# A change to a kernel

A Trainium2 kernel in raw Bass. Each change is traced through the code before it is run; then its result is given, and at the end why.

## The inputs

From the reference program:

~~~python
kernel_name = 'mk_cond_seq_d4_seqx_r4_68aaa9'
~~~

The reference program's inputs, by name, type and shape:

~~~text
x: float32 [16, 256, 256]
cond_256: float32 [16, 64]
fside_BxS_0: float32 [16, 256]
L0_cond_Wd: float32 [128, 256]
L0_cond_bd: float32 [128]
L0_cond_Wu: float32 [256, 128]
L0_cond_bu: float32 [256]
L0_cond_Wdd: float32 [32768, 64]
L0_cond_bdd: float32 [32768]
L0_cond_Wdu: float32 [32768, 64]
L0_cond_bdu: float32 [32768]
L1_cond_weight: float32 [256]
L1_cond_bias: float32 [256]
L1_cond_lin_w: float32 [256, 64]
L1_cond_lin_b: float32 [256]
L2_cond_W_t1: float32 [256, 64]
L2_cond_b_t1: float32 [256]
L2_cond_W_t2: float32 [256, 256]
L2_cond_b_t2: float32 [256]
L2_cond_W_c: float32 [1536, 256]
L2_cond_b_c: float32 [1536]
L2_cond_W_qkv: float32 [768, 256]
L2_cond_b_qkv: float32 [768]
L2_cond_W_o: float32 [256, 256]
L2_cond_b_o: float32 [256]
L2_cond_W_f1: float32 [1024, 256]
L2_cond_b_f1: float32 [1024]
L2_cond_W_f2: float32 [256, 1024]
L2_cond_b_f2: float32 [256]
L3_cond_norm_w: float32 [256, 64]
L3_cond_up_w: float32 [2048, 256]
L3_cond_down_w: float32 [256, 1024]
~~~

## The kernel

This version passes the check below. Parts that the changes do not touch are left out, as marked.

~~~python
from contextlib import ExitStack
import concourse.bass as bass
from concourse import mybir
F32 = mybir.dt.float32
F32R = mybir.dt.float32r
BF16 = mybir.dt.bfloat16
ALU = mybir.AluOpType
ACT = mybir.ActivationFunctionType
AX = mybir.AxisListType
P = 128
NB = 16
L = 256
D = 256
BN = 128
HC = 64
NH = 16
DH = D // NH
FF = 1024
RT = L // P
KT = D // P
FT = FF // P
NCH = 16
CHC = BN * D // NCH
QTS = 4
HALF = 512
DELTA = 0.1
EPS_LN = 1e-5
EPS_RMS = 1e-6
Q_MIN = 1e-5
ROUND = 1.5 * 2.0 ** 23
KQ = 3 * DH
KM = KQ + 2
PE_A = ["down", "up", "ht", "q", "k", "v"]
PE_S = [f"s{u}" for u in range(NH)]
PE_M = [f"m{g}" for g in range(4)]
# ... lines 36 to 46 stand in the diff
DVE_M = [f"{part}{g}" for g in range(4) for part in ("hi", "lo")]
DVE_O = ["rec0", "norm0", "rec1", "norm1"]
DVE_C = ["gate1", "st0", "st1", "ag0", "ag1", "n0", "n1", "gate2"]
DVE_D = ["h0", "h1", "amax0", "step0", "inv0", "back0", "ra0", "rb0",
         "h2", "h3", "amax1", "step1", "inv1", "back1", "ra1", "rb1", "y0", "y1"]
POOL_A = ["xbu", "ve0", "rs0", "w2", "x1", "xr", "ve1", "rs1", "lo"]
POOL_C = ["x2", "xr", "ve", "rs", "lo", "x3"]
POOL_D = ["ve", "rs", "lo"]
def at(steps, name, b):
    return b * len(steps) + (steps.index(name) + 1)
# ... lines 57 to 71 stand in the diff
    "POOL": """
        A.down A.up C.proj C.ln A.lna C.ht A.ln A.ht C.g3 C.xt""".split(),
  },
  "one": {
    "SP": """
        B.m0 A.load B.m1 B.m2 B.m3 A.k""".split(),
    "PE": """
        A.down A.up B.s0 B.s1 B.s2 B.s3 B.m0 B.s4 B.s5 B.s6 B.s7 A.ht B.m1 B.t0 B.s8 B.t1 B.s9 A.q B.t2 B.s10 B.o0 B.t3
        B.s11 B.o1 A.k B.t4 B.m2 B.t5 B.o2 B.s12 B.o3 A.v B.t6 B.o4 B.s13 B.t7 B.o5 B.s14 B.o6 B.o7 B.s15 B.t8 B.m3 B.t9
        B.t10 B.o8 B.t11 B.o9 B.t12 B.o10 B.t13 B.t14 B.o11 B.t15 B.o12 B.o13 B.o14 B.o15""".split(),
    "ACT": """
        A.down A.ht B.t0 B.t1 A.q B.t2 B.t3 B.t4 A.k B.t5 A.v B.t6 B.t7 B.t8 B.t9 B.t10 B.t11 B.t12 B.t13 B.t14 B.t15""".split(),
    "DVE": """
        A.up B.s0 B.s1 A.lna B.s2 B.s3 B.m0 A.ln B.s4 B.s5 A.lnb B.s6 B.s7 B.m1 B.s8 B.s9 B.s10 B.s11 B.m2 A.q B.s12 A.k
        B.s13 B.s14 A.cur B.s15 B.o7 B.m3 B.o15""".split(),
    "POOL": """
        A.down A.up A.lna A.ln A.ht""".split(),
  },
  "two": {
    "SP": """
        C.ot B.m0 A.load B.m1 B.m2 B.m3 A.k""".split(),
    "PE": """
        A.down C.ot A.up C.proj B.s0 B.s1 B.s2 B.s3 B.m0 C.ht B.s4 B.s5 C.f0 B.s6 B.s7 C.f1 C.f2 A.ht B.m1 B.s8 C.f3 B.t0
        B.s9 A.q B.t1 B.t2 B.s10 B.o0 B.t3 B.s11 A.k B.m2 B.t4 B.o1 B.o2 B.o3 B.t5 B.s12 A.v B.t6 B.s13 B.o4 C.g0 B.o5 B.t7
        B.o6 B.s14 B.o7 B.t8 B.s15 C.g1 B.t9 B.m3 B.t10 B.o8 B.o9 C.g2 B.t11 B.t12 B.o10 B.o11 B.t13 C.g3 B.o12 B.o13 B.t14
        B.t15 C.xt B.o14 B.o15""".split(),
    "ACT": """
        A.down C.ot C.ht C.f0 C.f1 A.ht C.f2 C.f3 B.t0 B.t1 B.t2 B.t3 A.q B.t4 A.k B.t5 B.t6 A.v B.t7 B.t8 B.t9 B.t10 B.t11
        B.t12 B.t13 B.t14 B.t15 C.xt""".split(),
    "DVE": """
        A.up C.proj B.s0 B.s1 B.s2 C.ln A.lna B.s3 C.lnb B.m0 A.ln B.s4 B.s5 A.lnb B.s6 B.s7 B.m1 B.s8 B.s9 B.s10 B.s11 B.m2
        A.q A.k B.s12 B.s13 B.s14 A.cur B.o7 B.s15 B.m3 C.g3 B.o15""".split(),
    "POOL": """
        A.down A.up C.proj C.ln A.lna A.ln C.ht A.ht C.g3 C.xt""".split(),
# ... lines 106 to 120 stand in the diff
    "POOL": """
        C.proj C.ln C.ht C.g3 C.xt""".split(),
  },
}
OWN_ORDER = {1: "one", 2: "two", NB: "drain"}
def order(slices, a, b, c, d):
    on = {"A": a, "B": b, "C": c, "D": d}
    out = []
    for name in slices:
        what = name[2:].rstrip("0123456789")
        if on[name[0]]:
            out.append((name[0], what, int(name[2 + len(what):] or 0)))
    return out
def cond_seq_kernel(nc, xT, x, hyper, base, cols, k64, rows, w_qkv, w_o, w_f1, w_f2, w_up, w_down, out,
                    rows_scratch, cur_scratch, qk_scratch):
    ctx = ExitStack()
    with ctx:
        def sb(name, shape, dt):
            return ctx.enter_context(nc.sbuf_tensor(name, shape, dt))
        def sem(name):
            return ctx.enter_context(nc.semaphore(name))
        wqkv_hi = sb("wqkv_hi", [P, KT, 3 * D], F32R)
        wqkv_lo_at = nc.sbuf_base
        wqkv_lo = sb("wqkv_lo", [P, KT, 3 * D], F32R)
        wf1_hi = sb("wf1_hi", [P, KT, FF], F32R)
        wf1_lo_at = nc.sbuf_base
        wf1_lo = sb("wf1_lo", [P, KT, FF], F32R)
        wup_hi = sb("wup_hi", [P, KT, 2 * FF], F32R)
# ... lines 149 to 151 left out
        wf2 = sb("wf2", [P, FT, D], F32)
        wq3 = sb("wq3", [P, FT, D], BF16)
# ... lines 154 to 157 left out
        identb = sb("identb", [P, P], BF16)
# ... lines 159 to 186 left out
        stA = sb("stA", [P, RT, 6], F32)
        mvA = sb("mvA", [P, RT, 2], F32)
        rsA = sb("rsA", [P, 2, RT], F32)
        nmax = sb("nmax", [P, 2, 8], F32)
        m_hi = sb("m_hi", [8, 2, P], F32R)
        m_lo = sb("m_lo", [8, 2, P], F32R)
        Pr = sb("Pr", [P, 3, 2 * L], F32)
        rec = sb("rec", [P, RT, 8], F32)
        o_t = sb("o_t", [P, RT, D], F32)
        oT = sb("oT", [P, KT, L], F32)
        xc = sb("xc", [P, RT, D], F32)
        xcr = sb("xcr", [P, RT, D], F32)
        stC = sb("stC", [P, RT, 6], F32)
        mvC = sb("mvC", [P, RT, 2], F32)
        rsC = sb("rsC", [P, 2, RT], F32)
        hC = sb("hC", [P, KT, L], F32)
        hC_hi = sb("hC_hi", [P, KT, L], F32R)
        hC_lo = sb("hC_lo", [P, KT, L], F32R)
        G = sb("G", [P, FT, L], F32)
        x3 = sb("x3", [P, 2, RT, D], F32)
        hD = sb("hD", [P, KT, L], F32)
        hD_hi = sb("hD_hi", [P, KT, L], F32R)
        hD_lo = sb("hD_lo", [P, KT, L], F32R)
        sq = sb("sq", [P, D], F32)
        gl_at = nc.sbuf_base
        gl = sb("gl", [P, 2, HALF], F32)
        hd = sb("hd", [P, FF], F32)
        ssD = sb("ssD", [P, RT], F32)
# ... lines 215 to 221 stand in the diff
            t = nc.alloc_sbuf_tensor_at(name, shape, dt, offset=stage_at)
            stage_at += 4 * words
            return t
        hyp = staged("hyp", [P, 4, CHC], F32, 4 * CHC)
        gen = staged("gen", [2 * NB, 4, CHC], F32, 4 * CHC)
        wc = staged("wc", [P, KT, 6 * D], F32, KT * 6 * D)
        base_t = staged("base_t", [P, 2, 2, D], F32, 4 * D)
        condbd = staged("condbd", [P, 2 * NB], F32, 2 * NB)
        c64 = staged("c64", [HC, NB + 3 * D], F32, NB + 3 * D)
        wt2 = staged("wt2", [P, KT, D], F32, KT * D)
        side = staged("side", [P, KT, NB], F32, KT * NB)
        zb = staged("zb", [P, 4, KT, NB], F32, 4 * KT * NB)
        s1 = staged("s1", [P, KT, NB], F32, KT * NB)
        s2 = staged("s2", [P, KT, NB], F32, KT * NB)
        assert stage_at <= nc.sbuf_base, (stage_at, nc.sbuf_base)
        row_t = nc.alloc_sbuf_tensor_at("row_t", [NB, 8 * D], F32, offset=wup_lo_at)
        tb = nc.alloc_sbuf_tensor_at("tb", [NB, 8, D], F32, offset=wup_lo_at + 32 * D)
        wqkv_raw = nc.alloc_sbuf_tensor_at("wqkv_raw", [P, KT * 3 * D], F32, offset=wqkv_lo_at)
        wf1_raw = nc.alloc_sbuf_tensor_at("wf1_raw", [P, KT * FF], F32, offset=wf1_lo_at)
        wup_raw = nc.alloc_sbuf_tensor_at("wup_raw", [P, KT * 2 * FF], F32, offset=wup_lo_at)
        wdn_raw = nc.alloc_sbuf_tensor_at("wdn_raw", [P, FT * D], F32, offset=gl_at)
        bank = [ctx.enter_context(nc.psum_tensor(f"bank{i}", [P, HALF], F32)) for i in range(8)]
        F_BANK = [bank[5], bank[1], bank[2], bank[5]]
        S_BANK = [bank[3 * (u % 2)] if u < 8 else bank[0] for u in range(NH)]
        pe_a, pe_s, pe_m, pe_t, pe_o, pe_c, pe_d = (sem(f"pe_{s}") for s in "asmtocd")
        act_a, act_t, act_c, act_d = (sem(f"act_{s}") for s in "atcd")
        dve_a, dve_s, dve_m, dve_o, dve_c, dve_d = (sem(f"dve_{s}") for s in "asmocd")
        pool_a, pool_c, pool_d = (sem(f"pool_{s}") for s in "acd")
        xT_in, x_in, cur_in, tA_in, tC_in = (sem(f"{s}_in") for s in ("xT", "x", "cur", "tA", "tC"))
        qh_out, ql_out, kh_out, kl_out = (sem(f"{s}_out") for s in ("qh", "ql", "kh", "kl"))
# ... lines 252 to 257 stand in the diff
        small_in, k64_in, side_in, row_in, wt2_in, wc_in, cond_in, base_in = (
            sem(f"{s}_in") for s in ("small", "k64", "side", "row", "wt2", "wc", "cond", "base"))
        wqkv_in, wo_in, wf1_in, wup_in, wf2_in, wdn_in = (sem(f"{s}_in") for s in ("wqkv", "wo", "wf1", "wup", "wf2", "wdn"))
        act_w, dve_w, pe_w, prep, zero = sem("act_w"), sem("dve_w"), sem("pe_w"), sem("prep"), sem("zero")
        cur_ready = sem("cur_ready")
        pre_pe, pre_act, ones_set = sem("pre_pe"), sem("pre_act"), sem("ones_set")
        rows_out, cond_clear = sem("rows_out"), sem("cond_clear")
        block = ctx.enter_context(nc.Block())
        PREP = ["z1", "d1", "r1", "s1", "z2a", "z2", "d2", "r2", "s2", "mod", "scale3", "tbl", "a12", "co",
                "tb1", "tb2", "c", "a1co", "a2bf", "w2", "identb"]
        PRE_PE = ["t1", "t2", "mod", "s3", "tb", "a12", "co"]
        ACT_W = ["qkv", "f1", "up"]
        DVE_W = ["base", "qkv", "f1", "up", "wabs", "mean", "inv", "wround", "wclip", "wq"]
        def turns(eng, body, engine, before={}):
            full = ORDERS["full"][engine]
            def alone(t):
                slices = order(ORDERS[OWN_ORDER.get(t, "full")][engine], t < NB, 1 <= t <= NB, 2 <= t <= NB + 1, t >= 3)
                if (t, None) in before:
                    before[t, None]()
                first = 0
                for k, one in enumerate(slices):
                    if (t, one) in before:
                        body(t, t % 2, slices[first:k])
                        before[t, one]()
                        first = k
                body(t, t % 2, slices[first:])
            for t in range(4):
                alone(t)
            with eng.Fori(4, NB - 2, 2) as t:
# ... lines 287 to 290 left out
        def past(eng, sem_, steps, name, b, back):
            if not isinstance(b, int) or b >= back:
                eng.wait_ge(sem_, at(steps, name, b - back))
        @block.sync
        def _(sp):
# ... lines 296 to 322 left out
                    generated(i, s)
            sp.dma_start(base_t[:, :, :, :].rearrange("p a b c -> p (a b c)"), base).then_inc(base_in, 16)
            sp.wait_ge(prep, PREP.index("a2bf") + 1)
            sp.dma_start(rows_scratch, tb[:, 0:5, :]).then_inc(rows_out, 16)
            def load_rows(b):
                sp.dma_start(xT_t[:, :, :], xT[bass.ds(b, 1)].rearrange("o p a b -> (o p) a b")).then_inc(xT_in, 16)
                sp.dma_start(x_t[:, :, :], x[bass.ds(b, 1)].rearrange("o p a b -> (o p) a b")).then_inc(x_in, 16)
            def load_weights(b):
                sp.dma_start(cur[:, :].rearrange("p (s n) -> p s n", s=2),
                             cur_scratch[:, bass.ds(b, 1)].rearrange("s o p n -> (o p) s n")).then_inc(cur_in, 16)
                sp.dma_start(tA[:, :, :].rearrange("p a b -> p (a b)"),
                             rows_scratch[bass.ds(b, 1), 0:2, :].rearrange("o a b -> o (a b)").to_broadcast([P, 2 * D])).then_inc(tA_in, 16)
            load_rows(0)
            for s in range(4):
                generated(NCH // 4 - 1, s)
            sp.wait_ge(rows_out, 16)
            for s in range(4):
                sp.wait_ge(gen_out[s], 16 * (NCH // 4))
            load_weights(0)
            sp.dma_start(wqkv_raw[:, :], w_qkv).then_inc(wqkv_in, 16)
            sp.wait_ge(prep, len(PREP))
            sp.dma_start(wf1_raw[:, :], w_f1).then_inc(wf1_in, 16)
            sp.dma_start(wup_raw[:, :], w_up).then_inc(wup_in, 16)
            def late_weights():
                sp.dma_start(wf2[:, :, :].rearrange("p k n -> p (k n)"), w_f2).then_inc(wf2_in, 16)
                sp.dma_start(wdn_raw[:, :], w_down).then_inc(wdn_in, 16)
            def turn(t, par, slices):
                a, b, c = t, t - 1, t - 2
# ... lines 351 to 356 stand in the diff
                        for parts, ready_hi, ready_lo, outs, w in (
                                ((q_hi, q_lo), "qhi1", "qlo1", (qh_out, ql_out), 0),
                                ((k_hi, k_lo), "khi1", "klo1", (kh_out, kl_out), 2)):
                            sp.wait_ge(act_a, at(ACT_A, ready_hi, a))
                            sp.dma_start(qk_scratch[w], parts[0][:, :, :].rearrange("p a b -> p (a b)").bitcast(F32)).then_inc(outs[0], 16)
                            sp.wait_ge(dve_a, at(DVE_A, ready_lo, a))
                            sp.dma_start(qk_scratch[w + 1], parts[1][:, :, :].rearrange("p a b -> p (a b)").bitcast(F32)).then_inc(outs[1], 16)
                        for outs, dst, srcs, arrived in (((qh_out, ql_out), Qp, (0, 0, 1), qp_in), ((kh_out, kl_out), Kp, (2, 3, 2), kp_in)):
                            sp.wait_ge(outs[0], 16 * a + 16)
                            sp.wait_ge(outs[1], 16 * a + 16)
                            if not isinstance(a, int) or a >= 2:
                                sp.wait_ge(pe_t, at(PE_T, "t15", a - 2))
                            for half in range(2):
                                for r, w in enumerate(srcs):
                                    sp.dma_start(
                                        dst[64 * half + DH * r:64 * half + DH * (r + 1), par, :, :].rearrange("d (j c) n -> d j (c n)", j=4).bitcast(F32),
                                        qk_scratch[w, 64 * half:64 * half + 64, :].rearrange("(j d) n -> d j n", j=4)).then_inc(arrived, 16)
                    elif (stage, what) == ("B", "m"):
                        sp.wait_ge(dve_m, at(DVE_M, f"lo{n}", b))
                        for half in range(2):
                            for row, part in ((KQ, m_hi), (KQ + 1, m_lo)):
                                src = part[4 * half:4 * half + 4, n % 2, :]
                                sp.dma_start(Qp[64 * half + row:64 * half + row + 1, 1 - par, 2 * n:2 * n + 2, :].bitcast(F32),
                                             src.bitcast(F32)).then_inc(mx_in[n], 16)
                    elif (stage, what) == ("A", "load"):
                        if not isinstance(t, int) or t + 1 < NB:
                            sp.wait_ge(pe_a, xT_used)
                            sp.wait_ge(pool_a, x_read)
                            sp.wait_ge(dve_a, x_used)
                            load_weights(upcoming)
                            load_rows(upcoming)
                    elif (stage, what) == ("C", "ot"):
                        past(sp, dve_c, DVE_C, "gate2", c, 1)
# ... lines 390 to 395 stand in the diff
            turns(sp, turn, "SP", {(1, None): late_weights})
            for r in range(RT):
                sp.wait_ge(y_out[r], 16 * NB)
        @block.tensor
        def _(pe):
            def three(dst, lhs, rhs, first, last):
                for i, (l, r) in enumerate(((lhs[0], rhs[0]), (lhs[1], rhs[0]), (lhs[0], rhs[1]))):
                    mm = pe.matmul(dst, l, r, start=first and i == 0, stop=last and i == 2)
                return mm
            def generate(i, s):
                pe.wait_ge(hyp_in[s], i * 16 + 16)
                for q in range(QTS):
                    if not isinstance(i, int) or i or s:
                        pe.wait_ge(gen_act if q % 2 == 0 else gen_dve, i * 8 + (2 * s + q // 2 - 1))
                    pe.matmul(bank[q][0:2 * NB, :], condbd[:, :], hyp[:, s, q * HALF:(q + 1) * HALF], start=True, stop=True).then_inc(hyp_mm, 1)
            pe.wait_ge(k64_in, 16)
            for m in range(KT):
                mm = pe.matmul(bank[4][:, m * NB:(m + 1) * NB], c64[:, NB + m * P:NB + (m + 1) * P], c64[:, 0:NB], start=True, stop=True)
            mm.then_inc(pre_pe, 1)
            pe.wait_ge(cond_in, 32)
            generate(0, 0)
            pe.wait_ge(wt2_in, 16)
            pe.wait_ge(prep, PREP.index("s1") + 1)
            for m in range(KT):
                for k in range(KT):
                    mm = pe.matmul(bank[5][:, m * NB:(m + 1) * NB], wt2[:, k, m * P:(m + 1) * P], s1[:, k, :], start=k == 0, stop=k == KT - 1)
            mm.then_inc(pre_pe, 1)
            generate(0, 1)
            pe.wait_ge(wc_in, 16)
            pe.wait_ge(prep, PREP.index("s2") + 1)
# ... lines 426 to 439 left out
            pe.wait_ge(prep, PREP.index("mod") + 1)
# ... lines 441 to 447 left out
            pe.wait_ge(prep, len(PREP))
            def with_qkv():
                pe.wait_ge(dve_w, at(DVE_W, "qkv", 0))
            def with_f1():
                pe.wait_ge(dve_w, at(DVE_W, "f1", 0))
# ... lines 453 to 458 left out
            def turn(t, par, slices):
                a, b, c, d = t, t - 1, t - 2, t - 3
                with_c = any(s[0] == "C" for s in slices)
# ... lines 462 to 550 left out
                def c_ot():
                    pe.wait_ge(dve_o, at(DVE_O, "norm1", c))
                    past(pe, dve_c, DVE_C, "gate2", c, 1)
                    if isinstance(c, int) and c == 0:
# ... lines 555 to 559 left out
                def c_proj():
                    pe.wait_ge(act_c, at(ACT_C, "ot", c))
# ... lines 562 to 571 left out
                def c_f(n):
                    if n == 0:
                        pe.wait_ge(pool_c, at(POOL_C, "lo", c))
                    if n == 3:
                        pe.wait_ge(act_c, at(ACT_C, "gelu1", c))
# ... lines 577 to 579 left out
                                       (hC_hi[:, k, :], hC_lo[:, k, :]), k == 0, k == KT - 1)
                    mm.then_inc(pe_c, 1)
                def c_g(n):
                    r = n // 2
                    if n == 0:
                        pe.wait_ge(act_c, at(ACT_C, "gelu7", c))
                        if not isinstance(a, int) or a < NB:
                            pe.wait_ge(dve_a, at(DVE_A, "klo1", a))
                    for k in range(4 * (n % 2), 4 * (n % 2) + 4):
                        mm = pe.matmul(bank[5][:, r * D:(r + 1) * D], G[:, k, r * P:(r + 1) * P], wf2[:, k, :], start=k == 0, stop=k == FT - 1)
                    if n == 3:
                        mm.then_inc(pe_c, 1)
                def c_xt():
                    pe.wait_ge(pool_c, at(POOL_C, "x3", c))
                    past(pe, dve_d, DVE_D, "y1", c, 1)
                    for k in range(KT):
                        for r in range(RT):
                            mm = pe.transpose(bank[6][:, k * L + r * P:k * L + (r + 1) * P], x3[:, par, r, k * P:(k + 1) * P], ident)
                    mm.then_inc(pe_d, 1)
                def d_u(n):
                    r, col = n // 2, (n % 2) * HALF
                    if n == 0:
                        pe.wait_ge(pool_d, at(POOL_D, "lo", d))
                    else:
                        pe.wait_ge(act_d, at(ACT_D, f"gelu{n - 1}", d))
                    lhs = [(hD_hi[:, k, r * P:(r + 1) * P], hD_lo[:, k, r * P:(r + 1) * P]) for k in range(KT)]
                    for k in range(KT):
                        c0 = FF + col
# ... lines 608 to 632 stand in the diff
                        {"down": a_down, "up": a_up, "ht": a_ht, "q": a_q, "k": a_k, "v": a_v}[what]()
                    elif stage == "B":
                        {"s": b_s, "m": b_m, "t": b_t, "o": b_o}[what](n)
                    elif stage == "C" and what in ("ot", "proj", "ht", "xt"):
# ... lines 637 to 644 stand in the diff
            def generated(i, s):
                if not isinstance(i, int):
                    act.wait_ge(gen_out[s], i * 16)
                for q in (0, 2):
                    act.wait_ge(hyp_mm, i * (4 * QTS) + (QTS * s + q + 1))
                    act.activation(gen[:, s, q * HALF:(q + 1) * HALF], bank[q][0:2 * NB, :], ACT.Copy).then_inc(gen_act, 1)
            act.wait_ge(prep, PREP.index("z1") + 1)
            act.activation(zb[:, 1], zb[:, 0], ACT.Exp, scale=-1.0).then_inc(pre_act, 1)
            generated(0, 0)
            act.wait_ge(prep, PREP.index("z2") + 1)
            act.activation(zb[:, 3], zb[:, 2], ACT.Exp, scale=-1.0).then_inc(pre_act, 1)
            generated(0, 1)
            generated(0, 2)
            act.wait_ge(prep, PREP.index("tbl") + 1)
            act.activation(tb[:, 6, :], tb[:, 5, :], ACT.Tanh).then_inc(pre_act, 1)
            generated(0, 3)
            def high_part(hi, raw, arrived):
                act.wait_ge(arrived, 16)
                act.activation(hi[:, :, :].rearrange("p k n -> p (k n)"), raw[:, :], ACT.Copy).then_inc(act_w, 1)
            with act.Fori(1, NCH // 4) as i:
                for s in range(4):
                    generated(i, s)
            act.wait_ge(rows_out, 16)
            act.wait_ge(prep, len(PREP))
            for s in range(4):
                act.wait_ge(gen_out[s], 16 * (NCH // 4))
            def qkv_weights():
                high_part(wqkv_hi, wqkv_raw, wqkv_in)
# ... lines 673 to 675 left out
            def turn(t, par, slices):
# ... lines 677 to 685 left out
                def a_ht():
                    act.wait_ge(pe_a, at(PE_A, "ht", a))
                    past(act, pool_a, POOL_A, "lo", a, 1)
                    modulate(hA, bank[4], 0, a, act_a)
                    act.wait_ge(act_a, at(ACT_A, "ev1", a))
                    past(act, pe_a, PE_A, "v", a, 1)
                    act.activation(hA_hi[:, :, :], hA[:, :, :], ACT.Copy).then_inc(act_a, 1)
                def a_parts(what, src, dst, bias, outs):
                    act.wait_ge(pe_a, at(PE_A, what, a))
                    if not isinstance(a, int) or a >= 1:
# ... lines 696 to 698 left out
                def a_v():
                    act.wait_ge(pe_a, at(PE_A, "v", a))
                    past(act, pe_o, PE_O, "o15", a, 2)
                    act.activation(Va[:, par, :, :, 0:DH], bank[4][:, :].rearrange("p (r h e) -> p r h e", r=RT, h=NH),
                                   ACT.Copy).then_inc(act_a, 1)
                def b_t(h):
# ... lines 705 to 707 left out
                    else:
                        past(act, pe_o, PE_O, "o15", b, 1)
                    act.activation(Pr[:, h % 3, :], bank[1 + h % 2][:, :], ACT.Exp, scale=DH ** -0.5).then_inc(act_t, 1)
                def c_ot():
                    act.wait_ge(pe_c, at(PE_C, "ot", c))
                    past(act, pe_c, PE_C, "proj", c, 1)
                    act.activation(oT[:, :, :].rearrange("p k n -> p (k n)"), bank[5][:, :], ACT.Copy).then_inc(act_c, 1)
                def c_ht():
                    act.wait_ge(pe_c, at(PE_C, "ht", c))
                    past(act, pool_c, POOL_C, "lo", c, 1)
                    modulate(hC, bank[5], 4, c, act_c)
                    act.wait_ge(act_c, at(ACT_C, "ev1", c))
                    past(act, pe_c, PE_C, "f3", c, 1)
                    act.activation(hC_hi[:, :, :], hC[:, :, :], ACT.Copy).then_inc(act_c, 1)
                def c_f(n):
                    act.wait_ge(pe_c, at(PE_C, f"f{n}", c))
                    past(act, pe_c, PE_C, "y", c, 1)
                    for m in (2 * n, 2 * n + 1):
                        act.activation(G[:, m, :], F_BANK[n][:, (m % 2) * L:(m % 2 + 1) * L], ACT.Gelu_apprx_tanh,
                                       bias=bf1[:, m:m + 1]).then_inc(act_c, 1)
                def c_xt():
                    act.wait_ge(pool_c, at(POOL_C, "x3", c))
                    for r in range(RT):
                        if r:
                            act.wait_ge(act_d, at(ACT_D, "sq0", c))
                        else:
                            past(act, pool_d, POOL_D, "ve", c, 1)
                            past(act, act_d, ACT_D, "sq1", c, 1)
                        act.activation(sq[:, :], x3[:, par, r, :], ACT.Square, scale=D ** -0.5, accum_out=ssD[:, r:r + 1]).then_inc(act_d, 1)
                    act.wait_ge(pe_d, at(PE_D, "xt", c))
                    past(act, pool_d, POOL_D, "lo", c, 1)
                    for k in range(KT):
                        act.activation(hD[:, k, :], bank[6][:, k * L:(k + 1) * L], ACT.Copy, scale=scale3[:, k, bass.ds(c, 1)]).then_inc(act_d, 1)
                    act.wait_ge(act_d, at(ACT_D, "ev1", c))
                    past(act, pe_d, PE_D, "v3", c, 1)
                    act.activation(hD_hi[:, :, :], hD[:, :, :], ACT.Copy).then_inc(act_d, 1)
                def d_u(n):
                    act.wait_ge(pe_d, at(PE_D, f"g{n}", d))
                    if n == 0:
                        act.wait_ge(pool_d, at(POOL_D, "rs", d))
                    if n >= 2:
                        act.wait_ge(dve_d, at(DVE_D, f"h{n - 2}", d))
# ... lines 750 to 762 stand in the diff
                            a_down()
                        elif what == "ht":
                            a_ht()
                        elif what == "q":
                            a_parts("q", bank[4], q_hi, bq, qh_out)
                        elif what == "k":
                            a_parts("k", bank[5], k_hi, bk, kh_out)
                        elif what == "v":
                            a_v()
                    elif stage == "B" and what == "t":
                        b_t(n)
                    elif stage == "C":
                        if what == "ot":
                            c_ot()
                        elif what == "ht":
                            c_ht()
                        elif what == "f":
                            c_f(n)
                        elif what == "xt":
                            c_xt()
# ... lines 783 to 790 stand in the diff
            def bcast(col, n):
                return col.unsqueeze(2).to_broadcast([P, col.shape[1], n])
            def z(i):
                return zb[:, i]
            done = [0]
            def step(ins):
                ins.then_inc(prep, 1)
                done[0] += 1
            def after_last():
                dve.wait_ge(prep, done[0])
            def generated(i, s):
                if not isinstance(i, int):
                    dve.wait_ge(gen_out[s], i * 16)
                for q in (1, 3):
                    dve.wait_ge(hyp_mm, i * (4 * QTS) + (QTS * s + q + 1))
                    dve.tensor_copy(gen[:, s, q * HALF:(q + 1) * HALF], bank[q][0:2 * NB, :]).then_inc(gen_dve, 1)
            mm4 = bank[4][:, 0:KT * NB].rearrange("p (k n) -> p k n", k=KT)
            mm5 = bank[5][:, 0:KT * NB].rearrange("p (k n) -> p k n", k=KT)
            dve.wait_ge(small_in, 16)
            dve.wait_ge(pre_pe, 1)
            step(dve.tensor_tensor(z(0), mm4, bcast(bt1, NB), ALU.add))
            dve.wait_ge(pre_act, 1)
            step(dve.tensor_scalar(z(1), z(1), 1.0, None, ALU.add))
            after_last()
            step(dve.reciprocal(z(1), z(1)))
            after_last()
            step(dve.tensor_tensor(s1[:, :, :], z(0), z(1), ALU.mult))
            generated(0, 0)
# ... lines 819 to 853 left out
            step(dve.tensor_copy(identb[:, :], ident))
            assert done[0] == len(PREP)
# ... lines 856 to 858 left out
            def low_part(hi, lo, raw, step_):
                dve.wait_ge(act_w, at(ACT_W, step_, 0))
                dve.tensor_tensor(lo[:, :, :].rearrange("p k n -> p (k n)"), raw[:, :],
                                  hi[:, :, :].rearrange("p k n -> p (k n)").bitcast(F32), ALU.subtract).then_inc(dve_w, 1)
# ... lines 863 to 865 left out
            dve.wait_ge(prep, len(PREP))
# ... lines 867 to 877 left out
            def late_weights():
                low_part(wf1_hi, wf1_lo, wf1_raw, "f1")
# ... lines 880 to 882 left out
            def ternary():
# ... lines 884 to 892 left out
                dve.tensor_scalar(wq3[:, :, :].rearrange("p k n -> p (k n)"), dwn, -1.0, None, ALU.max).then_inc(dve_w, 1)
            def turn(t, par, slices):
                a, b, c, d = t, t - 1, t - 2, t - 3
                def stats(src, st, mv, sem_, steps, names, batch):
                    values = [at(steps, names[r], batch) for r in range(RT)]
                    values = [v if isinstance(v, int) else dve.to_reg(v) for v in values]
                    for r in range(RT):
                        dve.bn_stats(st[:, r, :], src[:, r, :]).then_inc(sem_, 1)
                    for r in range(RT):
                        dve.wait_ge(prep, len(PREP))
# ... lines 903 to 908 left out
                def a_up():
                    dve.wait_ge(pe_a, at(PE_A, "up", a))
                    dve.wait_ge(pool_a, at(POOL_A, "xbu", a))
                    past(dve, pe_a, PE_A, "ht", a, 1)
# ... lines 913 to 926 left out
                def a_parts(what, src, hi, lo, bias, outs):
                    dve.wait_ge(act_a, at(ACT_A, f"{what}hi1", a))
                    if not isinstance(a, int) or a >= 1:
                        dve.wait_ge(outs, 16 * a)
                    for m in range(2):
                        dve.scalar_tensor_tensor(lo[:, m, :], src[:, m * L:(m + 1) * L], bias[:, m:m + 1], hi[:, m, :].bitcast(F32),
# ... lines 933 to 943 left out
                def b_m(g):
# ... lines 945 to 947 left out
                    elif not isinstance(b, int) or b >= 1:
                        dve.wait_ge(mx_in[g + 2], 64 * b)
                    dve.tensor_copy(m_hi[:, g % 2, :], bank[0][0:8, 0:P]).then_inc(dve_m, 1)
                    dve.wait_ge(dve_m, at(DVE_M, f"hi{g}", b))
                    dve.tensor_tensor(m_lo[:, g % 2, :], bank[0][0:8, 0:P], m_hi[:, g % 2, :].bitcast(F32), ALU.subtract).then_inc(dve_m, 1)
                def b_o(h):
# ... lines 954 to 959 left out
                    else:
                        past(dve, dve_o, DVE_O, "norm1", b, 1)
                        past(dve, pe_c, PE_C, "ot", b, 1)
# ... lines 963 to 970 left out
                def c_proj():
                    dve.wait_ge(pe_c, at(PE_C, "proj", c))
                    dve.wait_ge(tC_in, 16 * c + 16)
                    past(dve, pe_c, PE_C, "ht", c, 1)
# ... lines 975 to 981 left out
                    dve.wait_ge(pool_c, at(POOL_C, "rs", c))
                    dve.wait_ge(pool_c, at(POOL_C, "xr", c))
                    normalise(xc, mvC, rsC, dve_c)
                def c_g(n):
                    if n != 3:
                        return
                    dve.wait_ge(pe_c, at(PE_C, "y", c))
                    past(dve, dve_d, DVE_D, "y1", c, 2)
                    dve.tensor_tensor(x3[:, par, :, :], bank[5][:, :].rearrange("p (r n) -> p r n", r=RT), over_rows(tC[:, 1, :]),
                                      ALU.mult).then_inc(dve_c, 1)
                def d_u(n):
                    dve.wait_ge(pe_d, at(PE_D, f"v{n}", d))
                    dve.wait_ge(act_d, at(ACT_D, f"gelu{n}", d))
                    if n == 2:
                        dve.wait_ge(dve_d, at(DVE_D, "rb0", d))
                    elif n == 0:
                        past(dve, dve_d, DVE_D, "rb1", d, 1)
                    dve.scalar_tensor_tensor(hd[:, (n % 2) * HALF:(n % 2 + 1) * HALF], bank[7][:, :], rsD[:, 1, n // 2:n // 2 + 1],
                                             gl[:, n % 2, :], ALU.mult, ALU.mult).then_inc(dve_d, 1)
                def d_quant(r):
                    top, size, inv, back = (am[:, r, i:i + 1] for i in range(4))
                    dve.wait_ge(dve_d, at(DVE_D, f"h{2 * r + 1}", d))
                    dve.tensor_reduce(top, hd[:, :], AX.X, ALU.max, apply_absolute_value=True).then_inc(dve_d, 1)
                    dve.wait_ge(dve_d, at(DVE_D, f"amax{r}", d))
                    dve.tensor_scalar(size, top, Q_MIN, 1.0 / 127.0, ALU.max, ALU.mult).then_inc(dve_d, 1)
                    dve.wait_ge(dve_d, at(DVE_D, f"step{r}", d))
                    dve.reciprocal(inv, size).then_inc(dve_d, 1)
                    dve.tensor_tensor(back, size, wmean[:, 0:1], ALU.mult).then_inc(dve_d, 1)
# ... lines 1010 to 1016 stand in the diff
                    dve.wait_ge(dve_d, at(DVE_D, f"back{r}", d))
                    if not isinstance(d, int) or d >= 1:
                        dve.wait_ge(y_out[r], 16 * d)
                    dve.scalar_tensor_tensor(ys[:, r, :], bank[6][:, 0:D], am[:, r, 3:4], x3[:, 1 - par, r, :], ALU.mult, ALU.add).then_inc(dve_d, 1)
                for stage, what, n in slices:
                    if stage == "A":
                        if what == "up":
                            a_up()
                        elif what == "lna":
                            a_n0()
                        elif what == "ln":
                            a_ln()
                        elif what == "lnb":
                            a_n1()
                        elif what == "cur":
                            if not isinstance(t, int) or t + 1 < NB:
                                combine(t + 1)
                        elif what == "q":
                            a_parts("q", bank[4], q_hi, q_lo, bq, ql_out)
                        elif what == "k":
                            a_parts("k", bank[5], k_hi, k_lo, bk, kl_out)
                    elif stage == "B":
                        if what == "s":
                            b_s(n)
                        elif what == "m":
                            b_m(n)
                        elif what == "o":
                            b_o(n)
                    elif stage == "C":
# ... lines 1046 to 1053 left out
                    else:
                        if what == "u":
                            d_u(n)
                        elif what == "quant":
                            d_quant(n)
                        elif what == "y":
                            d_y(n)
            turns(dve, turn, "DVE", {(0, ("A", "ln", 0)): qkv_weights, (1, ("B", "o", 15)): late_weights, (2, ("B", "o", 15)): ternary})
        @block.gpsimd
        def _(pool):
# ... lines 1064 to 1073 left out
            pool.wait_ge(prep, len(PREP))
# ... lines 1075 to 1078 left out
            def turn(t, par, slices):
# ... lines 1080 to 1105 left out
                def low_part(lo, full, hi, sem_):
                    pool.tensor_tensor(lo[:, :, :], full[:, :, :], hi[:, :, :].bitcast(F32), ALU.subtract).then_inc(sem_, 1)
                def a_ht():
                    pool.wait_ge(act_a, at(ACT_A, "hi", a))
                    past(pool, pe_a, PE_A, "v", a, 1)
                    low_part(hA_lo, hA, hA_hi, pool_a)
                def c_ht():
                    pool.wait_ge(act_c, at(ACT_C, "hi", c))
                    past(pool, pe_c, PE_C, "f3", c, 1)
# ... lines 1115 to 1130 left out
                def c_xt():
                    pool.wait_ge(act_d, at(ACT_D, "sq1", c))
                    past(pool, act_d, ACT_D, "gelu3", c, 1)
                    past(pool, dve_d, DVE_D, "h3", c, 1)
                    rstd(ssD[:, :], rsD, eps_rms, pool_d, POOL_D, "ve", c)
                    pool.wait_ge(act_d, at(ACT_D, "hi", c))
                    past(pool, pe_d, PE_D, "v3", c, 1)
                    low_part(hD_lo, hD, hD_hi, pool_d)
                for stage, what, n in slices:
                    if stage == "A":
# ... lines 1141 to 1148 left out
                        elif what == "ht":
                            a_ht()
                    elif stage == "C":
# ... lines 1152 to 1155 left out
                        elif what == "ht":
# ... lines 1157 to 1159 left out
                        elif what == "xt":
# ... lines 1161 to 1214 left out
~~~

## The check

Each version is built for the chip and then run in the instruction-level simulator with its race detector on. The run must end, and the outputs must be finite and agree with the reference within bounds. A version can fail by a data race, a semaphore race, a deadlock, NaN or inf, wrong values, a read of memory that it has not written, or a refusal by the build. The simulator fills memory that was never written with NaN and refuses most reads of bytes that still belong to an earlier tile.

## Change 1, to the kernel above

~~~diff
--- before.py
+++ after.py
@@ -36,11 +36,11 @@
 PE_T = [f"t{h}" for h in range(NH)]
 PE_O = [f"o{h}" for h in range(NH)]
 PE_C = ["ot", "proj", "ht", "f0", "f1", "f2", "f3", "y"]
-PE_D = ["xt", "g0", "v0", "g1", "v1", "g2", "v2", "g3", "v3", "qt0", "y0", "qt1", "y1"]
+PE_D = ["xt", "g0", "v0", "g1", "v1", "g2", "v2", "g3", "v3", "y0", "y1"]
 ACT_A = ["relu", "ev0", "ev1", "hi", "qhi0", "qhi1", "khi0", "khi1", "v"]
 ACT_T = [f"exp{h}" for h in range(NH)]
 ACT_C = ["ot", "ev0", "ev1", "hi"] + [f"gelu{m}" for m in range(FT)]
-ACT_D = ["sq0", "sq1", "ev0", "ev1", "hi", "gelu0", "gelu1", "gelu2", "gelu3", "qt0", "qt1"]
+ACT_D = ["sq0", "sq1", "ev0", "ev1", "hi", "gelu0", "gelu1", "gelu2", "gelu3"]
 DVE_A = ["x0", "st0", "st1", "ag0", "ag1", "n0", "n1", "st2", "st3", "ag2", "ag3", "n2", "n3",
          "qlo0", "qlo1", "klo0", "klo1"]
 DVE_S = [f"max{u}" for u in range(NH)]
@@ -57,15 +57,15 @@
 ORDERS = {
   "full": {
     "SP": """
-        C.ot B.m0 A.load B.m1 B.m2 B.m3 A.k D.y0 D.y1""".split(),
+        C.ot B.m0 A.load D.qt0 B.m1 B.m2 B.m3 A.k D.qt1 D.y0 D.y1""".split(),
     "PE": """
         A.down B.s0 C.ot B.s1 A.up C.proj D.u0 B.s2 B.s3 D.u1 B.m0 C.ht B.s4 B.s5 D.u2 B.s6 B.s7 C.f0 C.f1 C.f2 A.ht B.m1
         C.f3 B.t0 B.s8 B.t1 D.u3 B.s9 A.q B.s10 B.o0 B.t2 B.s11 B.t3 B.o1 A.k B.t4 B.o2 B.m2 B.t5 B.o3 B.t6 B.s12 A.v B.o4
-        B.o5 B.s13 B.t7 C.g0 B.s14 B.o6 B.t8 B.s15 B.t9 B.o7 B.m3 C.g1 D.qt0 B.t10 C.g2 B.o8 D.y0 D.qt1 B.o9 B.o10 B.t11
-        B.t12 C.g3 B.t13 B.t14 B.o11 B.t15 B.o12 D.y1 B.o13 C.xt B.o14 B.o15""".split(),
+        B.o5 B.s13 B.t7 C.g0 B.s14 B.o6 B.t8 B.s15 B.t9 B.o7 B.m3 C.g1 B.t10 C.g2 B.o8 D.y0 B.o9 B.o10 B.t11 B.t12 C.g3
+        B.t13 B.t14 B.o11 B.t15 B.o12 D.y1 B.o13 C.xt B.o14 B.o15""".split(),
     "ACT": """
         A.down C.ot D.u0 D.u1 C.ht D.u2 C.f0 C.f1 C.f2 A.ht B.t0 B.t1 C.f3 B.t2 B.t3 A.q B.t4 A.k B.t5 B.t6 D.u3 B.t7 B.t8
-        B.t9 B.t10 D.qt0 B.t11 B.t12 A.v B.t13 D.qt1 B.t14 B.t15 C.xt""".split(),
+        B.t9 B.t10 B.t11 B.t12 A.v B.t13 B.t14 B.t15 C.xt""".split(),
     "DVE": """
         B.s0 A.up C.proj B.s1 A.lna C.ln D.u0 B.s2 B.s3 C.lnb B.m0 D.u1 A.ln B.s4 B.s5 D.quant0 B.s6 A.lnb B.s7 B.m1 D.u2
         B.s8 B.s9 B.s10 B.s11 A.q B.m2 A.k B.s12 D.u3 B.s13 B.s14 B.s15 B.o7 B.m3 D.quant1 D.y0 C.g3 D.y1 A.cur B.o15""".split(),
@@ -106,15 +106,15 @@
   },
   "drain": {
     "SP": """
-        C.ot B.m0 B.m1 B.m2 B.m3 D.y0 D.y1""".split(),
+        C.ot B.m0 D.qt0 B.m1 B.m2 B.m3 D.qt1 D.y0 D.y1""".split(),
     "PE": """
         C.ot B.s0 C.proj B.s1 B.s2 D.u0 B.s3 D.u1 B.m0 B.s4 C.ht B.s5 D.u2 B.s6 B.s7 C.f0 C.f1 C.f2 C.f3 B.m1 B.t0 B.s8 D.u3
         B.s9 B.t1 B.o0 B.t2 B.s10 B.t3 B.o1 B.s11 B.m2 B.o2 B.t4 B.o3 B.t5 B.t6 B.s12 B.o4 B.s13 B.o5 B.t7 C.g0 B.s14 B.o6
-        B.o7 B.s15 D.qt0 C.g1 B.t8 B.t9 B.m3 B.o8 B.t10 C.g2 D.y0 B.o9 B.t11 D.qt1 B.t12 B.o10 B.t13 B.o11 C.g3 B.o12 B.t14
-        B.t15 B.o13 D.y1 B.o14 B.o15 C.xt""".split(),
+        B.o7 B.s15 C.g1 B.t8 B.t9 B.m3 B.o8 B.t10 C.g2 D.y0 B.o9 B.t11 B.t12 B.o10 B.t13 B.o11 C.g3 B.o12 B.t14 B.t15 B.o13
+        D.y1 B.o14 B.o15 C.xt""".split(),
     "ACT": """
-        C.ot D.u0 D.u1 C.ht D.u2 C.f0 C.f1 C.f2 C.f3 B.t0 B.t1 B.t2 B.t3 B.t4 B.t5 D.u3 B.t6 B.t7 D.qt0 B.t8 B.t9 B.t10
-        B.t11 D.qt1 B.t12 B.t13 B.t14 B.t15 C.xt""".split(),
+        C.ot D.u0 D.u1 C.ht D.u2 C.f0 C.f1 C.f2 C.f3 B.t0 B.t1 B.t2 B.t3 B.t4 B.t5 D.u3 B.t6 B.t7 B.t8 B.t9 B.t10 B.t11
+        B.t12 B.t13 B.t14 B.t15 C.xt""".split(),
     "DVE": """
         B.s0 C.proj B.s1 C.ln D.u0 C.lnb B.s2 B.s3 B.m0 B.s4 D.u1 B.s5 B.s6 D.quant0 B.s7 B.m1 D.u2 B.s8 B.s9 B.s10 B.s11
         B.m2 B.s12 B.s13 B.s14 D.u3 B.s15 B.o7 B.m3 D.quant1 D.y0 C.g3 D.y1 B.o15""".split(),
@@ -215,7 +215,7 @@
         rsD = sb("rsD", [P, 2, RT], F32)
         am = sb("am", [P, RT, 4], F32)
         qi = sb("qi", [P, RT, FF], BF16)
-        qT = sb("qT", [P, FT, P], BF16)
+        qT = sb("qT", [P, RT, FT, P], BF16)
         ys = sb("ys", [P, RT, D], F32)
         def staged(name, shape, dt, words):
             nonlocal stage_at
@@ -252,6 +252,7 @@
         qp_in, kp_in = sem("qp_in"), sem("kp_in")
         mx_in = [sem(f"mx_in{g}") for g in range(4)]
         y_out = [sem(f"y_out{r}") for r in range(RT)]
+        qt_in = [sem(f"qt_in{r}") for r in range(RT)]
         hyp_in = [sem(f"hyp_in{i}") for i in range(4)]
         gen_out = [sem(f"gen_out{i}") for i in range(4)]
         hyp_mm, gen_act, gen_dve = sem("hyp_mm"), sem("gen_act"), sem("gen_dve")
@@ -351,6 +352,8 @@
                 index = lambda v: v if isinstance(v, int) else sp.snap(v)
                 upcoming, gated, stored = index(t + 1), index(t - 2), index(t - 3)
                 value = lambda v: v if isinstance(v, int) else sp.to_reg(v)
+                rounded = [value(at(DVE_D, f"rb{r}", t - 3)) for r in range(RT)]
+                multiplied = [value(at(PE_D, f"y{r}", t - 4)) if not isinstance(t, int) or t >= 4 else None for r in range(RT)]
                 xT_used, x_read, x_used = value(at(PE_A, "up", a)), value(at(POOL_A, "xr", a)), value(at(DVE_A, "x0", a))
                 for stage, what, n in slices:
                     if (stage, what) == ("A", "k"):
@@ -390,6 +393,12 @@
                         past(sp, pool_c, POOL_C, "xr", c, 1)
                         sp.dma_start(tC[:, :, :].rearrange("p a b -> p (a b)"),
                                      rows_scratch[bass.ds(gated, 1), 2:5, :].rearrange("o a b -> o (a b)").to_broadcast([P, 3 * D])).then_inc(tC_in, 16)
+                    elif (stage, what) == ("D", "qt"):
+                        sp.wait_ge(prep, len(PREP))
+                        sp.wait_ge(dve_d, rounded[n])
+                        if multiplied[n] is not None:
+                            sp.wait_ge(pe_d, multiplied[n])
+                        sp.dma_start_transpose(qT[:, n, :, :], qi[:, n, :]).then_inc(qt_in[n], 16)
                     elif (stage, what) == ("D", "y"):
                         sp.wait_ge(dve_d, at(DVE_D, f"y{n}", t - 3))
                         sp.dma_start(out[bass.ds(stored, 1), n * P:(n + 1) * P, :].rearrange("o p n -> (o p) n"), ys[:, n, :]).then_inc(y_out[n], 16)
@@ -608,25 +617,18 @@
                         mm = three(bank[6][:, :], lhs[k], (wup_hi[:, k, c0:c0 + HALF], wup_lo[:, k, c0:c0 + HALF]), k == 0, k == KT - 1)
                     mm.then_inc(pe_d, 1)
                     if n == 0:
-                        past(pe, act_d, ACT_D, "qt1", d, 1)
+                        past(pe, dve_d, DVE_D, "h3", d, 1)
                     else:
                         pe.wait_ge(dve_d, at(DVE_D, f"h{n - 1}", d))
                     for k in range(KT):
                         mm = three(bank[7][:, :], lhs[k], (wup_hi[:, k, col:col + HALF], wup_lo[:, k, col:col + HALF]), k == 0, k == KT - 1)
                     mm.then_inc(pe_d, 1)
-                def d_qt(r):
-                    pe.wait_ge(dve_d, at(DVE_D, "h3" if r == 0 else "rb1", d))
-                    if r == 1:
-                        pe.wait_ge(act_d, at(ACT_D, "qt0", d))
-                    for k in range(FT):
-                        mm = pe.transpose(bank[7][:, :].bitcast(BF16)[:, k * P:(k + 1) * P], qi[:, r, k * P:(k + 1) * P], identb[:, :])
-                    mm.then_inc(pe_d, 1)
                 def d_y(r):
-                    pe.wait_ge(act_d, at(ACT_D, f"qt{r}", d))
+                    pe.wait_ge(qt_in[r], 16 * d + 16)
                     if r == 1:
                         pe.wait_ge(dve_d, at(DVE_D, "y0", d))
                     for k in range(FT):
-                        mm = pe.matmul(bank[6][:, 0:D], qT[:, k, :], wq3[:, k, :], start=k == 0, stop=k == FT - 1)
+                        mm = pe.matmul(bank[6][:, 0:D], qT[:, r, k, :], wq3[:, k, :], start=k == 0, stop=k == FT - 1)
                     mm.then_inc(pe_d, 1)
                 for stage, what, n in slices:
                     if stage == "A" and what in ("down", "up", "ht", "q", "k", "v"):
@@ -637,8 +639,8 @@
                         {"ot": c_ot, "proj": c_proj, "ht": c_ht, "xt": c_xt}[what]()
                     elif stage == "C" and what in ("f", "g"):
                         {"f": c_f, "g": c_g}[what](n)
-                    elif stage == "D" and what in ("u", "qt", "y"):
-                        {"u": d_u, "qt": d_qt, "y": d_y}[what](n)
+                    elif stage == "D" and what in ("u", "y"):
+                        {"u": d_u, "y": d_y}[what](n)
             turns(pe, turn, "PE", {(0, ("A", "q", 0)): with_qkv, (2, None): with_f1, (3, None): with_up})
         @block.scalar
         def _(act):
@@ -750,13 +752,6 @@
                     else:
                         past(act, dve_d, DVE_D, f"h{n + 2}", d, 1)
                     act.activation(gl[:, n % 2, :], bank[6][:, :], ACT.Gelu, scale=rsD[:, 1, n // 2:n // 2 + 1]).then_inc(act_d, 1)
-                def d_qt(r):
-                    act.wait_ge(pe_d, at(PE_D, f"qt{r}", d))
-                    if r:
-                        act.wait_ge(pe_d, at(PE_D, "y0", d))
-                    else:
-                        past(act, pe_d, PE_D, "y1", d, 1)
-                    act.activation(qT[:, :, :].rearrange("p k n -> p (k n)"), bank[7][:, :].bitcast(BF16), ACT.Copy).then_inc(act_d, 1)
                 for stage, what, n in slices:
                     if stage == "A":
                         if what == "down":
@@ -783,8 +778,6 @@
                     elif stage == "D":
                         if what == "u":
                             d_u(n)
-                        elif what == "qt":
-                            d_qt(n)
             turns(act, turn, "ACT", {(0, ("A", "ht", 0)): qkv_weights, (1, None): late_weights})
         @block.vector
         def _(dve):
@@ -1010,7 +1003,8 @@
                     dve.wait_ge(dve_d, at(DVE_D, f"inv{r}", d))
                     dve.tensor_scalar(hd[:, :], hd[:, :], inv, ROUND, ALU.mult, ALU.add).then_inc(dve_d, 1)
                     dve.wait_ge(dve_d, at(DVE_D, f"ra{r}", d))
-                    past(dve, pe_d, PE_D, f"qt{r}", d, 1)
+                    if not isinstance(d, int) or d >= 1:
+                        dve.wait_ge(qt_in[r], 16 * d)
                     dve.tensor_scalar(qi[:, r, :], hd[:, :], -ROUND, 127.0, ALU.add, ALU.min).then_inc(dve_d, 1)
                 def d_y(r):
                     dve.wait_ge(pe_d, at(PE_D, f"y{r}", d))
~~~

### Trace

1. The hunks, in order.
   - `PE_D` loses `qt0`/`qt1` (13 to 11 steps). `ACT_D` loses `qt0`/`qt1` (11 to 9).
   - In "full" and "drain", SP gains `D.qt0` and `D.qt1`, while PE and ACT lose them.
   - `qT` grows from `[P, FT, P]` to `[P, RT, FT, P]` in BF16.
   - New semaphores `qt_in[0]` and `qt_in[1]`.
   - The SP turn gains the values `rounded` and `multiplied`, and a branch issuing `dma_start_transpose` from `qi[:, n]` to `qT[:, n]`.
   - PE `d_u(0)` waits for `h3` of the previous batch before writing bank 7. `d_qt` goes. `d_y` waits on `qt_in[r]` and reads `qT[:, r]`.
   - ACT `d_qt`, the copy from bank 7 to `qT`, goes.
   - DVE `d_quant` waits on `qt_in[r]` in place of PE's `qt{r}`.

2. Step counts. PE per batch: xt, g0, v0, ..., g3, v3 make 9 increments, plus y0 and y1, giving 11. ACT per batch: sq0, sq1, ev0, ev1, hi and four gelus make 9. Both lists match the remaining `then_inc` calls, so the later `at(...)` values stay aligned.

3. Space and shape. `qT` goes from 8*128*2 = 2048 to 4096 bytes per partition. Growth is 2 KiB, and the total cannot be formed because several allocations are left out. The source `qi[:, n, :]` is [128, 1024] BF16 and the destination is [128, 8, 128], an eight-block transpose. The Trainium skill asks for HWDGE issue, a 2-byte dtype, an SBUF destination, partitions in multiples of 16 and 32-byte alignment. SP, BF16, 128 partitions and 2048-byte slices agree. How the builder folds the 3-D destination is not shown. The values match the old PE result if out[p, k, n] = in[n, k*128+p].

4. Transposes on one stream. Only SP issues them in the printed code, so the corruption between two streams does not arise from the new lines.

5. `qi` and `qT` reuse. SP waits `dve_d >= at(DVE_D, "rb0", d)`, so `qi[:, 0]` has been written. For d = 0, `multiplied` is None. For d = 1 it is `at(PE_D, "y0", 0)` = 10, so the first reads of `qT[:, 0]` are done. DVE's next write of `qi[:, r]` waits `qt_in[r] >= 16*d`, the full count of the earlier transfers. PE's `d_y` waits `16*d + 16`. Each semaphore has at most one transfer in flight, because transfer d+1 needs `rb` of d+1, which waited for transfer d. These close.

6. Is there a slot cycle on SP in "full"? `D.qt0` stands before `B.m1`, and DVE has `D.quant0` before `B.m1`. `D.qt1` stands after `A.k`; DVE's `A.k` comes before `D.quant1`. PE's `D.y0` needs `D.qt0`, long issued. PE's `D.y1` needs `D.qt1`, whose `quant1` on DVE precedes `D.y0`. DVE's `D.y0` waits only for PE's `y0`, and PE's `y0` does not need `D.qt1`. "drain" has the same relations. No cycle.

7. Bank 7. The old last reader was ACT's `qt1`. Now the last reader is DVE's `d_u(3)`, which increments `h3`. PE's first write in `d_u(0)` waits `past(pe, dve_d, DVE_D, "h3", d, 1)`. Closed.

8. Bank 6. Its users in stage D are PE `d_u`'s gate matmuls, ACT's `gl` activation reading `bank[6][:, :]`, and `d_y` writing `bank[6][:, 0:D]`. The last gate group is `g3`, read by `gelu3`. Does anything hold `d_y(0)` until `gelu3` has finished?
   - Formerly `d_qt(0)` on PE waited for `h3`, and DVE's `d_u(3)` waits `act_d >= gelu3`. `d_y(0)` also waited for `act_d` at `qt0`, a count past `gelu3`. Both waits are gone.
   - The new wait is `qt_in[0] >= 16*d + 16`. It rests on `rb0`. `D.quant0` waits for `h1` and precedes `D.u2` and `D.u3` on DVE, so `rb0` says nothing about `gelu3`.
   - PE's own `d_u(3)` waits `gelu2` before `g3` and `h2` before `v3`. Neither covers `gelu3`.

9. Does another slice cover it in the steady turns? In "full", PE has `B.m3` before `D.y0`, and DVE has `D.u3 B.s13 B.s14 B.s15`. `B.m3` needs the maxima through `s15`, produced after DVE itself waited for `gelu3`. PE's `B.m` body is left out, but it must consume those maxima. In "drain", DVE has `D.u3 B.s15` and PE has `B.m3` before `D.y0`. So turns 3 to 16 are probably ordered through stage B.

10. The turns without stage B. The `order` call enables B only for `1 <= t <= NB`, C for `2 <= t <= NB + 1`, and D for `t >= 3`. D's batch 15 therefore needs t = 18, and batch 14 runs at t = 17. `OWN_ORDER` names only 1, 2 and 16, so both use "full".
    - At t = 17, PE runs `... C.f3 D.u3 C.g0 C.g1 C.g2 D.y0 ...`. `C.g0` waits for ACT's `gelu7` of stage C, but ACT's order is `C.f3` then `D.u3`, so that signal precedes `gelu3` of stage D. With a = 17 its other wait is skipped. `C.g1` and `C.g2` wait for nothing. `D.y0` remains uncovered.
    - At t = 18, PE runs `D.u0 D.u1 D.u2 D.u3 D.y0 D.y1`. `D.y0` waits only `qt_in[0] >= 256`. No stage B or C slice exists to help.

11. What may happen at t = 18. ACT's `gelu3` starts once `g3` is signalled and reads all 512 columns of bank 6. PE issues the `v3` matmuls after `h2`, then `D.y0` after the transpose, writing columns 0:256 of the same bank on all 128 partitions. In likely timing `gelu3` ends during `v3`, so the values may come out right. No wait says so, however: the TensorE write and the ScalarE read have no ordering path. The Trainium skill's PSUM page says TensorE and ScalarE in one bank and quadrant must be guarded by a semaphore, because the hardware does not arbitrate.

12. Second `y` and `C.xt`. `d_y(1)` waits for DVE's `y0`, which comes after `D.u3` on DVE and hence after its wait for `gelu3`; bank 6 is safe there. `C.xt` waits for the previous batch's `y1` and ACT's `ev1` still reaches PE through Pool's `lo`. Only `d_y(0)` is exposed.

13. Weighing. The transposed buffers, the counts and the queue orders hold. The removed `h3`/`qt0` waits also guarded `gelu3`'s read of bank 6, and the replacement guards only `qT`. Stage B hides the loss until t = 16; at t = 17 and 18 nothing does. The printed lines make this missing order certain whatever the timing, so a race detector should report bank 6 between `gelu3` and `D.y0`. A build refusal of the transposing transfer is the smaller alternative. The forecast is a data race.

Verdict before the run: it fails with a data race (chance of passing: 12 in 100).

### Result

The version failed with a data race.

~~~text
PsumBankConflict: PSUM bank conflict (core 0): PE WRITE(bank6) and the earlier Activation READ(bank6) both use PSUM bank 6, partitions 0-31, and nothing orders them: the earlier instruction is Activation instruction #765 and engine PE is only synchronized with Activation instructions through #764.
Prior Instruction I-6002 : ACT Activation wait:S[dve_d]>=254 out=[dt.float32@gl_set+512:[[1024, 128], [1, 512]]] in=[dt.float32@bank6_set:[[512, 128], [1, 512]], 0, dt.float32@rsD_set+3:[[4, 128], [1, 1]], 0] func=ActivationFunctionType.Gelu  update:S[act_d]++1
Current Instruction I-4509 :  PE Matmult wait:S[qt_in0]>=240 out=[dt.float32@bank6_set:[[512, 128], [1, 256]]] in=[dt.bfloat16@wq3_set:[[2048, 128], [1, 256]], dt.bfloat16@qT_set:[[2048, 128], [1, 128]]] start_tensor_calc=True stop_tensor_calc=False tile_size=(128, 128) tile_position=(0, 0) 
~~~

## Trying a fix

Steps 8 and 10 found this. PE's wait `qt_in0` >= 240 is 16 * 14 + 16, so `D.y0` of batch 14 at t = 17. ACT's `dve_d` >= 254 is 18 * 14 + 2, `h1`, hence `gelu3` reading bank 6. `d_y(0)` must wait for `gelu3`.

~~~diff
--- before.py
+++ after.py
@@ -626,5 +626,7 @@
                 def d_y(r):
                     pe.wait_ge(qt_in[r], 16 * d + 16)
-                    if r == 1:
+                    if r == 0:
+                        pe.wait_ge(act_d, at(ACT_D, "gelu3", d))
+                    else:
                         pe.wait_ge(dve_d, at(DVE_D, "y0", d))
                     for k in range(FT):
~~~

`at(ACT_D, "gelu3", d)` is 9 * d + 9, the last increment of the batch on `act_d`, so bank 6 is read before `D.y0` writes it. ACT's `D.u3` itself waits only for `g3` and `h1`, both ahead of `D.y0`, and before the change `d_y(0)` already waited for `qt0`, which ACT issued after `gelu3`, so no cycle forms, and `d_y(1)` keeps its wait for `y0`. Only the wait changes, no count or space. The remaining risk is the block layout of the transposing transfer, whose values the race may have hidden. Chance of passing: 85 in 100.

The patched version passed the check.

The pass confirms that the wait for `gelu3` in `d_y(0)` closes the race and that the block layout of the transposing transfer, the forecast's open risk, gives right values; the patched version was not run on a chip. The patch cures the fault. It gives up only an overlap of `gelu3` with `D.y0`, which the passing kernel did not allow either. `d_y(1)` already waits for `y0`, so no second place needs mending.

## Why change 1 failed

The Trainium skill's PSUM page gives the rule: a TensorE write and a ScalarE read in one bank and quadrant need a semaphore between them. Before the change, `d_qt(0)` on PE waited for `h3`, which DVE produces after waiting for `gelu3`, and `d_y(0)` waited for `qt0` on `act_d`. On a chip an overlap could raise `PSUM_COLLISION` or spoil data.

The trace in hindsight. The forecast of a data race was right, and by the real cause. Step 8 decided it, and step 10 named the turn in which it was reported.

Two statements are short. Step 8 says "Its users in stage D are" and lists three, but DVE's `d_y` also reads `bank[6][:, 0:D]`. The waits for `y0` and `y1` in step 12 cover that read. Step 6 is false where it says that DVE's `D.y0` "waits only for PE's `y0`": its code also waits for `back0` on `dve_d` and, from the second batch on, for `y_out[0]` at `16 * d`. The first comes from `D.quant0`, earlier on DVE, and the second from stores of earlier turns, so the finding of no cycle stands. The other numbers recount: 11 and 9 steps, 4096 bytes, count 10, 256 at t = 18.

Step 9 rested on the left-out PE `B.m` body and said "probably"; a first report at t = 17 agrees with it. The doubts in step 3 about space and the 3-D destination, and in step 13 about a build refusal, are settled: the kernel built, and the patched version passed with the same transposing transfer. The likely timing in step 11 was not tested.

To carry over. When a step or a wait is removed or replaced, list every buffer that its waits also guarded, here `gelu3`'s read of bank 6. Check each of them in every kind of turn, including those in which a stage that hides the loss is switched off, here the last two.
